# A change to a kernel

A Trainium2 kernel in Tile for eight cores. Each change is traced through the code before it is run; then its result is given, and at the end why.

## The inputs

From the reference program:

~~~python
kernel_name = 'mk_hybrid_d1_jaxref_r8_67dea5'
~~~

The reference program's inputs, by name, type and shape, before any split over the cores:

~~~text
L0_attn_a_x: bfloat16 [8, 512, 128]
L0_attn_a_Wi: bfloat16 [128, 512]
L0_attn_a_bi: bfloat16 [512]
L0_attn_a_Wx: bfloat16 [256, 384]
L0_attn_a_bx: bfloat16 [384]
L0_attn_a_Wdt: bfloat16 [64, 256]
L0_attn_a_bdt: bfloat16 [256]
L0_attn_a_A_log: bfloat16 [256, 64]
L0_attn_a_Dp: bfloat16 [256]
L0_attn_a_Wo: bfloat16 [256, 128]
L0_attn_a_bo: bfloat16 [128]
L0_attn_a_gamma: bfloat16 [128]
L0_attn_a_beta: bfloat16 [128]
L0_attn_b_Lambda_re: bfloat16 [64]
L0_attn_b_Lambda_im: bfloat16 [64]
L0_attn_b_B: bfloat16 [64, 128, 2]
L0_attn_b_C: bfloat16 [128, 64, 2]
L0_attn_b_D: bfloat16 [128]
L0_attn_b_log_step: bfloat16 [64, 1]
L0_ffn_Wg: bfloat16 [128, 8]
L0_ffn_W1: bfloat16 [8, 128, 256]
L0_ffn_W2: bfloat16 [8, 128, 256]
L0_ffn_W3: bfloat16 [8, 256, 128]
~~~

## The kernel

This version passes the check below.

~~~python
import math
import concourse.bass as bass
import concourse.tile as tile
from concourse import mybir
BF = mybir.dt.bfloat16
FP16 = mybir.dt.float16
F32 = mybir.dt.float32
I32 = mybir.dt.int32
ALU = mybir.AluOpType
ACT = mybir.ActivationFunctionType
L, D, DI, NS = 512, 128, 256, 64
NCH, CT = 4, 128
CHUNKS = ((0, 128), (128, 128), (256, 128), (384, 128))
SEG = 129
NAA = 4
UE = 16 * SEG
NE, HID = 8, 256
TWO_PI = 2.0 * math.pi
MAGIC = 12582912.0
def input_shard_spec():
    return {"L0_attn_a_x": (("core_a", "core_b", "hbm"), None, None)}
def kernel(tc, ins, outs):
    nc = tc.nc
    V, S, P, T, SY = nc.vector, nc.scalar, nc.gpsimd, nc.tensor, nc.sync
    g = {k[3:]: v for k, v in ins.items()}
    out = outs[0]
    from contextlib import ExitStack
    with ExitStack() as es, nc.allow_non_contiguous_dma(reason="small parameter loads"):
        cst = es.enter_context(tc.tile_pool(name="cst", bufs=1))
        big = es.enter_context(tc.tile_pool(name="big", bufs=2))
        dr = es.enter_context(tc.tile_pool(name="dr", bufs=1, space=bass.MemoryType.DRAM))
        psY = es.enter_context(tc.tile_pool(name="psY", bufs=2, space=bass.MemoryType.PSUM))
        psM = es.enter_context(tc.tile_pool(name="psM", bufs=6, space=bass.MemoryType.PSUM))
        def ct(shape, dt, name):
            return cst.tile(shape, dt, name=name)
        def mm_ps(shape=None, dt=F32):
            return psM.tile(shape or [128, 512], dt, name="psm")
        man = es.enter_context(tc.manual_schedule(engines={mybir.EngineType.Activation, mybir.EngineType.DVE,
                                                           mybir.EngineType.Pool, mybir.EngineType.PE, mybir.EngineType.SP}))
        x_sb = ct([128, NCH, D], BF, "x_sb")
        xr = g["attn_a_x"][0].rearrange("(c p) d -> p c d", p=128)
        wi = ct([128, 4 * 128], BF, "wi")
        wx = ct([128, 2, 384], BF, "wx")
        wdt = ct([64, DI], BF, "wdt")
        bi = ct([128, 4], BF, "bi")
        bx = ct([128, 3], BF, "bx")
        bxB = ct([64, 1], BF, "bxB")
        bdt = ct([128, 2], BF, "bdt")
        bdt2 = ct([128, 4], BF, "bdt2")
        dp = ct([128, 2], BF, "dp")
        alog = ct([128, 2, NS], BF, "alog")
        lp = ct([128, 3], BF, "lp")
        wo = ct([128, 2, D], BF, "wo")
        borow = ct([1, D], BF, "borow")
        gam = ct([128, D], BF, "gam")
        bet = ct([128, D], BF, "bet")
        dvec = ct([128, 1], BF, "dvec")
        w1 = ct([128, NE, HID], BF, "w1")
        w2 = ct([128, NE, HID], BF, "w2")
        w3 = ct([128, NE, 2, D], BF, "w3")
        wg = ct([128, NE], BF, "wg")
        bsb = ct([128, 2 * D], BF, "bsb")
        csb = ct([128, 2 * NS], BF, "csb")
        wof = ct([128, 2, D], F32, "wof")
        borf = ct([1, D], F32, "borf")
        onesf = ct([1, 128], F32, "onesf")
        def colvec(eng, t, src):
            eng.dma_start(out=t[:], in_=src[:].rearrange("(k p) -> p k", p=128))
        SY.dma_start(out=x_sb[:, 0:1, :], in_=xr[:, 0:1, :])
        S.dma_start(out=wi[:], in_=g["attn_a_Wi"][:, :])
        S.dma_start(out=wx[:], in_=g["attn_a_Wx"][:, :].rearrange("(k p) n -> p k n", p=128))
        colvec(SY, bi, g["attn_a_bi"])
        SY.dma_start(out=wdt[:], in_=g["attn_a_Wdt"][:, :])
        colvec(SY, bx, g["attn_a_bx"])
        colvec(SY, bdt, g["attn_a_bdt"])
        SY.dma_start(out=bxB[:], in_=g["attn_a_bx"][64:128].unsqueeze(1))
        for half in range(2):
            SY.dma_start(out=bdt2[64 * half:64 * half + 64, :], in_=g["attn_a_bdt"][:].rearrange("(b p) -> p b", p=64))
        SY.dma_start(out=x_sb[:, 1:4, :], in_=xr[:, 1:4, :])
        SY.dma_start(out=bet[:], in_=g["attn_a_beta"][:].unsqueeze(0).broadcast_to([128, D]))
        def tabs(name):
            S.preload_act_table_set(name)
        EXPT, SILU, SPLUS = "natural_log_exp_and_others", "silu_and_others", "softplus"
        ident = ct([128, 128], FP16, "ident")
        identf = ct([128, 128], F32, "identf")
        ones_f = ct([128, 128], BF, "ones_f")
        a_f = ct([128, 2, NS], F32, "a_f")
        DG0 = 32
        alog2 = ct([128, 4, NS], BF, "alog2")
        dgA = ct([128, 4, NS - DG0, 64], FP16, "dgA")
        dd = ct([128, 4, L], FP16, "dd")
        ident2 = ct([128, 64], FP16, "ident2")
        wdt2 = ct([64, 4, 2, 64], BF, "wdt2")
        V.memset(ones_f[:], 1.0)
        P.dma_start(out=alog[:], in_=g["attn_a_A_log"][:, :].rearrange("(h p) n -> p h n", p=128))
        P.affine_select(out=identf[:], in_=ones_f[:], pattern=[[-1, 128]], base=0, channel_multiplier=1,
                        compare_op=ALU.is_equal, fill=0.0)
        for half in range(2):
            P.dma_start(out=alog2[64 * half:64 * half + 64], in_=g["attn_a_A_log"][:, :].rearrange("(b p) n -> p b n", p=64))
        P.tensor_copy(out=ident[:], in_=identf[:])
        P.tensor_tensor(out=ident2[:], in0=ident[:, 0:64], in1=ident[:, 64:128], op=ALU.add)
        AAs = [ct([128, UE], F32, f"AA{i}") for i in range(NAA)]
        for a_ in AAs:
            P.memset(a_[:].rearrange("p (n t) -> p n t", t=SEG)[:, :, 0:1], 0.0)
        def sm(name, w=1):
            return ct([128, w], F32, "s5_" + name)
        lre, step, th, rho = sm("lre"), sm("step"), sm("th"), sm("rho")
        cs = sm("cs", 2)
        rrs = [sm("rr0"), sm("rr1")]
        xn = ct([128, NCH, D], F32, "xn")
        xb = ct([128, NCH, D], F32, "xb")
        delta = ct([128, 2, L], F32, "delta")
        u = ct([128, 2, L], F32, "u")
        g1 = ct([128, 2, L], F32, "g1")
        g2 = ct([128, 2, L], F32, "g2")
        bdram = dr.tile([NS, L], F32, name="bdram")
        outc = ct([128, NCH, D], BF, "outc")
        cy = ct([128, 2, NS], F32, "cy")
        xp = es.enter_context(tc.tile_pool(name="xp", bufs=3, reuse_waits="tile"))
        pro_es = ExitStack()
        pro = pro_es.enter_context(tc.tile_pool(name="pro", bufs=1))
        def pt(shape, dt, name):
            return pro.tile(shape, dt, name=name)
        mvs = pt([128, NCH, 2], F32, "mv")
        xnh = pt([128, L], FP16, "xnh")
        xnl = pt([128, L], FP16, "xnl")
        xs = pt([128, 2, L], F32, "xs")
        xsh = pt([128, 2, L], FP16, "xsh")
        xsl = pt([128, 2, L], FP16, "xsl")
        sres = pt([128, 2, L], F32, "sres")
        cf = pt([128, 2, L], F32, "cf")
        dB = pt([64, L], FP16, "dB")
        Bh = pt([64, CT], FP16, "Bh")
        Bl = pt([64, CT], FP16, "Bl")
        Bf = pt([64, L], F32, "Bf")
        eps = ct([128, 1], F32, "eps")
        V.memset(eps[:], 1e-5)
        def rstd(var, n):
            lv = xp.tile([128, n], F32, name=f"lv{n}")
            r = xp.tile([128, n], F32, name=f"rs{n}")
            S.activation(out=lv[:], in_=var, func=ACT.Ln, bias=eps[:])
            S.activation(out=r[:], in_=lv[:], func=ACT.Exp, scale=-0.5)
            return r
        def drain(*gs):
            for g_ in gs:
                for _ in g_:
                    pass
        def diag_build():
            a_2 = pt([128, 4, NS - DG0], F32, "a_2")
            a_hi = pt([128, 4, NS - DG0], FP16, "a_hi")
            a_s = pt([128, 4, NS - DG0], F32, "a_s")
            S.activation(out=a_2[:], in_=alog2[:, :, DG0:NS], func=ACT.Exp)
            yield
            P.tensor_scalar(out=a_2[:], in0=a_2[:], scalar1=-1.0, scalar2=-60000.0, op0=ALU.mult, op1=ALU.max)
            P.tensor_copy(out=a_hi[:], in_=a_2[:])
            P.tensor_copy(out=a_s[0:64], in_=a_hi[0:64])
            P.tensor_tensor(out=a_s[64:128], in0=a_2[64:128], in1=a_hi[64:128], op=ALU.subtract)
            yield
            W = 8
            for j in range(0, NS - DG0, W):
                for b in range(4):
                    P.tensor_tensor(out=dgA[:, b, j:j + W, :], in0=ident2[:].unsqueeze(1).broadcast_to([128, W, 64]),
                                    in1=a_s[:, b, j:j + W].unsqueeze(2).broadcast_to([128, W, 64]), op=ALU.mult)
                    if b % 2 == 1:
                        yield
        def p_inproj(blk, t0, n):
            ps = mm_ps([128, n])
            T.matmul(ps[:], wi[:, blk * 128:(blk + 1) * 128], xnh[:, t0:t0 + n], start=True, stop=False)
            T.matmul(ps[:], wi[:, blk * 128:(blk + 1) * 128], xnl[:, t0:t0 + n], start=False, stop=True)
            return ps
        def xdbl(lo, hi, t0, n):
            ps = mm_ps([128, n])
            i = 0
            for t_ in (xsh, xsl):
                for k in range(2):
                    T.matmul(ps[:hi - lo], wx[:, k, lo:hi], t_[:, k, t0:t0 + n], start=(i == 0), stop=(i == 3))
                    i += 1
            return ps
        def front(c0, n, extra_silu):
            t0, n_ = 128 * c0, 128 * n
            ts = slice(t0, t0 + n_)
            st = pt([128, n, 6], F32, f"st{c0}")
            for c in range(n):
                V.bn_stats(out=st[:, c, :], in_=x_sb[:, c0 + c, :])
            for c in range(n):
                V.bn_aggr(out=mvs[:, c0 + c, :], in_=st[:, c, :])
            if extra_silu:
                yield
            r = rstd(mvs[:, c0:c0 + n, 1], n)
            if extra_silu:
                yield
            else:
                S.activation(out=a_f[:], in_=alog[:], func=ACT.Exp)
                tabs(SILU)
            psT = mm_ps([128, n_])
            for c in range(n):
                V.tensor_scalar(out=xn[:, c0 + c, :], in0=x_sb[:, c0 + c, :], scalar1=mvs[:, c0 + c, 0:1], scalar2=r[:, c:c + 1],
                                op0=ALU.subtract, op1=ALU.mult)
                T.transpose(psT[:, c * 128:(c + 1) * 128], xn[:, c0 + c, :], identf[:])
            yield
            if extra_silu:
                S.activation(out=xnh[:, ts], in_=psT[:], func=ACT.Copy)
                yield
            else:
                V.tensor_copy(out=xnh[:, ts], in_=psT[:])
            V.tensor_tensor(out=xnl[:, ts], in0=psT[:], in1=xnh[:, ts], op=ALU.subtract)
            pss = [p_inproj(blk, t0, n_) for blk in range(2)]
            if not extra_silu:
                V.tensor_copy(out=wdt2[:], in_=wdt[:].rearrange("p (b m) -> p b m", b=4).unsqueeze(2).broadcast_to([64, 4, 2, 64]))
            yield
            if extra_silu:
                tabs(SILU)
            for blk in range(2):
                S.activation(out=xs[:, blk, ts], in_=pss[blk][:], func=ACT.Silu, bias=bi[:, blk:blk + 1])
            if extra_silu:
                for blk in range(2):
                    ps = p_inproj(2 + blk, 0, L)
                    S.activation(out=sres[:, blk, :], in_=ps[:], func=ACT.Silu, bias=bi[:, 2 + blk:3 + blk])
                for j in range(2):
                    S.activation(out=cs[:, j:j + 1], in_=rrs[j][:], func=ACT.Sin)
                tabs(EXPT)
            else:
                tabs(SPLUS)
            yield
            for blk in range(2):
                V.tensor_copy(out=xsh[:, blk, ts], in_=xs[:, blk, ts])
            for blk in range(2):
                V.tensor_tensor(out=xsl[:, blk, ts], in0=xs[:, blk, ts], in1=xsh[:, blk, ts], op=ALU.subtract)
            psd = xdbl(0, 64, t0, n_)
            psb = xdbl(64, 128, t0, n_)
            yield
            V.tensor_scalar(out=dB[:, ts], in0=psd[0:64, :], scalar1=bx[0:64, 0:1], scalar2=None, op0=ALU.add)
            S.activation(out=Bf[:, ts], in_=psb[0:64, :], func=ACT.Identity, bias=bxB[:])
            if not extra_silu:
                V.tensor_copy(out=Bh[:], in_=Bf[:, ts])
                V.tensor_tensor(out=Bl[:], in0=Bf[:, ts], in1=Bh[:], op=ALU.subtract)
            SY.dma_start(out=bdram[:, ts], in_=Bf[:, ts])
            psx = []
            for h in range(2):
                ps = mm_ps([128, n_])
                T.matmul(ps[:], wdt[:, h * 128:(h + 1) * 128], dB[:, ts], start=True, stop=True)
                psx.append(ps)
            if extra_silu:
                tabs(SPLUS)
            for h in range(2):
                S.activation(out=delta[:, h, ts], in_=psx[h][:], func=ACT.Softplus, bias=bdt[:, h:h + 1])
            for b in range(4):
                ps = mm_ps([128, n_])
                T.matmul(ps[:], wdt2[:, b].rearrange("p r m -> p (r m)"), dB[:, ts], start=True, stop=True)
                S.activation(out=dd[:, b, ts], in_=ps[:], func=ACT.Softplus, bias=bdt2[:, b:b + 1])
            tabs(EXPT)
            yield
            if extra_silu:
                yield
            for h in range(2):
                V.tensor_tensor(out=u[:, h, ts], in0=delta[:, h, ts], in1=xs[:, h, ts], op=ALU.mult)
        def late_loads():
            colvec(SY, dp, g["attn_a_Dp"])
            for half in range(2):
                ps_ = slice(64 * half, 64 * half + 64)
                SY.dma_start(out=lp[ps_, 0:1], in_=g["attn_b_Lambda_re"][:].unsqueeze(1))
                SY.dma_start(out=lp[ps_, 1:2], in_=g["attn_b_Lambda_im"][:].unsqueeze(1))
                SY.dma_start(out=lp[ps_, 2:3], in_=g["attn_b_log_step"][:, :])
            SY.dma_start(out=gam[:], in_=g["attn_a_gamma"][:].unsqueeze(0).broadcast_to([128, D]))
            SY.dma_start(out=dvec[:], in_=g["attn_b_D"][:].unsqueeze(1))
            SY.dma_start(out=borow[:], in_=g["attn_a_bo"][:].unsqueeze(0))
            SY.dma_start(out=wo[:], in_=g["attn_a_Wo"][:, :].rearrange("(k p) n -> p k n", p=128))
            for half in range(2):
                ps_ = slice(64 * half, 64 * half + 64)
                SY.dma_start(out=bsb[ps_, :], in_=g["attn_b_B"][:, :, :].rearrange("p h r -> p (h r)"))
            SY.dma_start(out=csb[:], in_=g["attn_b_C"][:, :, :].rearrange("h p r -> h (p r)"))
            SY.dma_start(out=wg[:], in_=g["ffn_Wg"][:, :])
        def w_loads():
            SY.dma_start(out=w1[:], in_=g["ffn_W1"][:, :, :].rearrange("e c h -> c e h"))
            SY.dma_start(out=w2[:], in_=g["ffn_W2"][:, :, :].rearrange("e c h -> c e h"))
            SY.dma_start(out=w3[:], in_=g["ffn_W3"][:, :, :].rearrange("e (b p) c -> p e b c", p=128))
        def angles():
            P.tensor_scalar(out=lre[:], in0=lp[:, 0:1], scalar1=-1e-4, scalar2=None, op0=ALU.min)
            S.activation(out=step[:], in_=lp[:, 2:3], func=ACT.Exp)
            yield
            S.activation(out=rho[:], in_=lre[:], func=ACT.Exp, scale=step[:])
            P.tensor_tensor(out=th[:], in0=lp[:, 1:2], in1=step[:], op=ALU.mult)
            for j, off in ((0, 0.25), (1, 0.0)):
                kk, rr = sm(f"kk{j}"), rrs[j]
                P.tensor_scalar(out=kk[:], in0=th[:], scalar1=1.0 / TWO_PI, scalar2=off, op0=ALU.mult, op1=ALU.add)
                P.tensor_scalar(out=kk[:], in0=kk[:], scalar1=MAGIC, scalar2=None, op0=ALU.add)
                P.tensor_scalar(out=kk[:], in0=kk[:], scalar1=-MAGIC, scalar2=None, op0=ALU.add)
                P.tensor_scalar(out=rr[:], in0=th[:], scalar1=off * TWO_PI, scalar2=None, op0=ALU.add)
                P.tensor_scalar(out=kk[:], in0=kk[:], scalar1=-TWO_PI, scalar2=None, op0=ALU.mult)
                P.tensor_tensor(out=rr[:], in0=rr[:], in1=kk[:], op=ALU.add)
                P.tensor_scalar(out=rr[:], in0=rr[:], scalar1=3.1415925, scalar2=-3.1415925, op0=ALU.min, op1=ALU.max)
        def late_prologue():
            for h in range(2):
                ps = xdbl(128 + 128 * h, 256 + 128 * h, 0, L)
                yield
                S.activation(out=cf[:, h, :], in_=ps[:], func=ACT.Identity, bias=bx[:, 1 + h:2 + h])
            yield
            for h in range(2):
                P.tensor_tensor(out=g1[:, h, :], in0=cf[:, h, :], in1=sres[:, h, :], op=ALU.mult)
                yield
            for h in range(2):
                V.scalar_tensor_tensor(out=g2[:, h, :], in0=xs[:, h, :], scalar=dp[:, h:h + 1], in1=sres[:, h, :],
                                       op0=ALU.mult, op1=ALU.mult)
                yield
            P.tensor_tensor(out=xb[:], in0=x_sb[:], in1=bet[:].unsqueeze(1).broadcast_to([128, NCH, D]), op=ALU.add)
            P.tensor_copy(out=wof[:], in_=wo[:])
            P.tensor_copy(out=borf[:], in_=borow[:])
            P.memset(onesf[:], 1.0)
        ubs, hhs, bosd, ypd, X = {}, {}, {}, {}, {}
        units = []
        for ci, (t0, n_) in enumerate(CHUNKS):
            nq = UE // (n_ + 1)
            for q in range(NS // nq):
                for h in range(2):
                    units.append((ci, t0, n_, nq, q * nq, h))
        NU = len(units)
        first_of = {}
        for i, x_ in enumerate(units):
            first_of.setdefault(x_[0], i)
        def v3(t, n_):
            return t[:].rearrange("p (n t) -> p n t", t=SEG)
        def bos_load(qi):
            ci, t0, n_, nq, n0, h = units[qi]
            t = big.tile([128, nq, n_], F32, name="bos")
            SY.dma_start(out=t[:], in_=bdram[n0:n0 + nq, t0:t0 + n_].unsqueeze(0).broadcast_to([128, nq, n_]))
            bosd[ci, n0] = t
        def halfrange(s):
            qi, p = s // 2, s % 2
            nq = units[qi][3]
            return qi, p, range(p * nq // 2, (p + 1) * nq // 2)
        def exps(s):
            if s >= 2 * NU:
                return
            qi, p, jr = halfrange(s)
            ci, t0, n_, nq, n0, h = units[qi]
            AA = AAs[qi % NAA]
            if n0 >= (DG0 if ci == 0 else 48):
                for j in range(jr[0], jr[-1] + 1, 4):
                    pe = mm_ps([128, 4, CT])
                    for m in range(4):
                        for s2 in range(2):
                            T.matmul(pe[64 * s2:64 * s2 + 64, m, :], dgA[:, 2 * h + s2, n0 - DG0 + j + m, :], dd[:, 2 * h + s2, t0:t0 + n_],
                                     start=True, stop=True)
                    S.activation(out=v3(AA, n_)[:, j:j + 4, 1:SEG], in_=pe[:], func=ACT.Exp)
                return
            for j in jr:
                S.activation(out=v3(AA, n_)[:, j, 1:SEG], in_=delta[:, h, t0:t0 + n_], func=ACT.Exp, scale=a_f[:, h, n0 + j:n0 + j + 1])
        bps = []
        def bcast_first():
            for j in range(4):
                ps = mm_ps([128, 4, 128])
                for m in range(4):
                    n = 4 * j + m
                    T.matmul(ps[:, m, :], ident[0:64, n:n + 1].broadcast_to([64, 128]), Bh[:], start=True, stop=False)
                    T.matmul(ps[:, m, :], ident[0:64, n:n + 1].broadcast_to([64, 128]), Bl[:], start=False, stop=True)
                bps.append(ps)
        def ubm(s):
            if s >= 2 * NU:
                return
            qi, p, jr = halfrange(s)
            ci, t0, n_, nq, n0, h = units[qi]
            if p == 0:
                ubs[qi] = big.tile([128, UE], F32, name="ub")
            ub = ubs[qi]
            uu = u[:, h, t0:t0 + n_].unsqueeze(1)
            a, b = jr[0], jr[-1] + 1
            if qi < 2:
                for j in range(2 * p, 2 * p + 2):
                    V.tensor_tensor(out=v3(ub, n_)[:, 4 * j:4 * j + 4, 1:SEG], in0=bps[j][:], in1=uu.broadcast_to([128, 4, n_]), op=ALU.mult)
            else:
                (V if qi < 3 else P).tensor_tensor(out=v3(ub, n_)[:, a:b, 1:SEG], in0=bosd[ci, n0][:, a:b, :], in1=uu.broadcast_to([128, b - a, n_]), op=ALU.mult)
            if p == 0:
                if ci > 0:
                    P.tensor_copy(out=v3(ub, n_)[:, :, 0], in_=cy[:, h, n0:n0 + nq])
                else:
                    (V if qi < 4 else P).memset(v3(ub, n_)[:, :, 0:1], 0.0)
        def scan(s, part=0, parts=1):
            qi, p, jr = halfrange(s)
            ci, t0, n_, nq, n0, h = units[qi]
            if p == 0 and part == 0:
                hhs[qi] = big.tile([128, UE], F32, name="hh")
            hh = hhs[qi]
            w = UE // 2 // parts
            sl = slice(p * UE // 2 + part * w, p * UE // 2 + (part + 1) * w)
            V.tensor_tensor_scan(out=hh[:, sl], data0=AAs[qi % NAA][:, sl], data1=ubs[qi][:, sl], initial=0.0, op0=ALU.mult, op1=ALU.add)
        def ymm(s, part=0, parts=1):
            if s < 0:
                return
            qi, p, jr = halfrange(s)
            ci, t0, n_, nq, n0, h = units[qi]
            hh = hhs[qi]
            a, b = jr[0], jr[-1] + 1
            k_ = len(jr) // parts
            jr = jr[part * k_:(part + 1) * k_]
            first = first_of[ci] == qi and p == 0 and part == 0
            last = p == 1 and (qi + 1 == NU or units[qi + 1][0] != ci)
            if first:
                yp = psY.tile([128, 2, 128], F32, name="yp")
                for k in range(n_ // 128):
                    ypd[t0 // 128 + k] = (yp, 128 * k)
            ypt = ypd[t0 // 128][0]
            if ci < NCH - 1 and p == 1 and part == parts - 1:
                P.tensor_copy(out=cy[:, h, n0:n0 + nq], in_=v3(hh, n_)[:, :, n_])
            for n in jr:
                T.matmul(ypt[:, h, 0:n_], identf[:], v3(hh, n_)[:, n, 1:SEG], start=(first and n == 0), stop=(last and n == nq - 1))
        def s5_consts(G):
            COS = ct([128, L], F32, "COS")
            SIN = ct([128, L], F32, "SIN")
            dgD = ct([128, 128], F32, "dgD")
            rho_t = ct([128, CT], F32, "rho_t")
            bbT = ct([128, 2, 128], F32, "bbT")
            ccT = ct([128, 2, 128], F32, "ccT")
            X["s5"] = (COS, SIN, bbT, ccT, dgD, rho_t)
            G.memset(COS[:, 0:1], 1.0)
            G.memset(SIN[:, 0:1], 0.0)
            cc = ct([128, 10, 2], F32, "s5_cc")
            G.tensor_copy(out=cc[:, 0, :], in_=cs[:])
            tq = ct([128, 2, 256], F32, "s5t")
            t3 = ct([128, 2], F32, "s5s")
            n_ = 1
            for k in range(9):
                ck, sk = cc[:, k, 0:1], cc[:, k, 1:2]
                S.activation(out=tq[:, 0, :n_], in_=SIN[:, :n_], func=ACT.Copy, scale=sk)
                S.activation(out=tq[:, 1, :n_], in_=COS[:, :n_], func=ACT.Copy, scale=sk)
                V.tensor_tensor(out=t3[:], in0=cc[:, k, :], in1=sk.broadcast_to([128, 2]), op=ALU.mult)
                yield
                V.scalar_tensor_tensor(out=COS[:, n_:2 * n_], in0=COS[:, :n_], scalar=ck, in1=tq[:, 0, :n_], op0=ALU.mult, op1=ALU.subtract)
                V.scalar_tensor_tensor(out=SIN[:, n_:2 * n_], in0=SIN[:, :n_], scalar=ck, in1=tq[:, 1, :n_], op0=ALU.mult, op1=ALU.add)
                V.scalar_tensor_tensor(out=cc[:, k + 1, 0:1], in0=ck, scalar=ck, in1=t3[:, 1:2], op0=ALU.mult, op1=ALU.subtract)
                V.tensor_tensor(out=cc[:, k + 1, 1:2], in0=t3[:, 0:1], in1=t3[:, 0:1], op=ALU.add)
                n_ *= 2
                yield
            fre, fim, nr, ni, den, t_ = sm("fre"), sm("fim"), sm("nr"), sm("ni"), sm("den"), sm("t_")
            lim = sm("lim")
            G.tensor_copy(out=lim[:], in_=lp[:, 1:2])
            G.tensor_tensor(out=nr[:], in0=cs[:, 0:1], in1=rho[:], op=ALU.mult)
            G.tensor_scalar(out=nr[:], in0=nr[:], scalar1=-1.0, scalar2=None, op0=ALU.add)
            G.tensor_tensor(out=ni[:], in0=cs[:, 1:2], in1=rho[:], op=ALU.mult)
            G.tensor_tensor(out=den[:], in0=lre[:], in1=lre[:], op=ALU.mult)
            G.tensor_tensor(out=t_[:], in0=lim[:], in1=lim[:], op=ALU.mult)
            G.tensor_tensor(out=den[:], in0=den[:], in1=t_[:], op=ALU.add)
            yield
            V.reciprocal(out=den[:], in_=den[:])
            yield
            t2 = sm("t2")
            G.tensor_tensor(out=t_[:], in0=ni[:], in1=lim[:], op=ALU.mult)
            G.tensor_tensor(out=t2[:], in0=nr[:], in1=lre[:], op=ALU.mult)
            G.tensor_tensor(out=fre[:], in0=t2[:], in1=t_[:], op=ALU.add)
            G.tensor_tensor(out=fre[:], in0=fre[:], in1=den[:], op=ALU.mult)
            G.tensor_tensor(out=t_[:], in0=nr[:], in1=lim[:], op=ALU.mult)
            G.tensor_tensor(out=t2[:], in0=ni[:], in1=lre[:], op=ALU.mult)
            G.tensor_tensor(out=fim[:], in0=t2[:], in1=t_[:], op=ALU.subtract)
            G.tensor_tensor(out=fim[:], in0=fim[:], in1=den[:], op=ALU.mult)
            co = ct([128, 4], F32, "s5_co")
            for ps_, cols in ((slice(0, 64), (fre, (fim, -1.0), fim, fre)), (slice(64, 128), (fim, fre, (fre, -1.0), fim))):
                for j, it in enumerate(cols):
                    if isinstance(it, tuple):
                        G.tensor_scalar(out=co[ps_, j:j + 1], in0=it[0][ps_, :], scalar1=it[1], scalar2=None, op0=ALU.mult)
                    else:
                        G.tensor_copy(out=co[ps_, j:j + 1], in_=it[ps_, :])
            yield
            b3 = bsb[:].rearrange("p (h r) -> p h r", r=2)
            psbb = mm_ps([128, 2, 128])
            bbs = []
            for j in range(2):
                t1 = ct([128, D], F32, f"s5b{j}")
                bb = ct([128, D], F32, f"s5bb{j}")
                V.tensor_scalar(out=t1[:], in0=b3[:, :, 0], scalar1=co[:, 2 * j:2 * j + 1], scalar2=None, op0=ALU.mult)
                V.scalar_tensor_tensor(out=bb[:], in0=b3[:, :, 1], scalar=co[:, 2 * j + 1:2 * j + 2], in1=t1[:], op0=ALU.mult, op1=ALU.add)
                T.transpose(psbb[:, j, :], bb[:], identf[:])
            yield
            yield
            V.tensor_copy(out=bbT[:], in_=psbb[:])
            c3 = csb[:].rearrange("h (p r) -> h p r", r=2)
            c2 = ct([128, 2, 2, NS], F32, "c2")
            G.tensor_copy(out=c2[:, 0, 0, :], in_=c3[:, :, 0])
            G.tensor_scalar(out=c2[:, 0, 1, :], in0=c3[:, :, 1], scalar1=-1.0, scalar2=None, op0=ALU.mult)
            G.tensor_copy(out=c2[:, 1, 0, :], in_=c2[:, 0, 1, :])
            G.tensor_scalar(out=c2[:, 1, 1, :], in0=c3[:, :, 0], scalar1=-1.0, scalar2=None, op0=ALU.mult)
            pscc = mm_ps([128, 2, 128])
            for j in range(2):
                T.transpose(pscc[:, j, :], c2[:, j].rearrange("p a n -> p (a n)"), identf[:])
            V.tensor_scalar(out=dgD[:], in0=identf[:], scalar1=dvec[:], scalar2=None, op0=ALU.mult)
            P.tensor_copy(out=rho_t[:], in_=rho[:].broadcast_to([128, CT]))
            yield
            yield
            V.tensor_copy(out=ccT[:], in_=pscc[:])
        def chain(cs_, E, late=False):
            nc_ = len(cs_)
            R = range(nc_)
            def wt(shape, dt, name):
                return [wk.tile(shape, dt, name=f"{name}{i}") for i in R]
            def xt(shape, dt, name):
                return [xp.tile(shape, dt, name=f"{name}{i}") for i in R]
            def stats(ts_):
                mv = xp.tile([128, nc_, 2], F32, name=f"mv_{nc_}")
                st = wk.tile([128, nc_, 6], F32, name=f"st_{nc_}")
                for i in R:
                    V.bn_stats(out=st[:, i, :], in_=ts_[i][:])
                for i in R:
                    V.bn_aggr(out=mv[:, i, :], in_=st[:, i, :])
                return mv
            def norm(ts_, mv, r, name):
                o = wt([128, D], F32, name)
                for i in R:
                    V.tensor_scalar(out=o[i][:], in0=ts_[i][:], scalar1=mv[:, i, 0:1], scalar2=r[:, i:i + 1], op0=ALU.subtract, op1=ALU.mult)
                return o
            def tsl(i):
                return slice(cs_[i] * CT, (cs_[i] + 1) * CT)
            y1 = wt([128, 2, CT], F32, "y1")
            for i in R:
                yp, off = ypd[cs_[i]]
                V.tensor_tensor(out=y1[i][:], in0=yp[:, :, off:off + 128], in1=g1[:, :, tsl(i)], op=ALU.mult)
            yield
            for i in R:
                E.tensor_tensor(out=y1[i][:], in0=y1[i][:], in1=g2[:, :, tsl(i)], op=ALU.add)
            pz = [mm_ps([128, D]) for i in R]
            for i in R:
                T.matmul(pz[i][:], onesf[:], borf[:], start=True, stop=False)
                for h in range(2):
                    T.matmul(pz[i][:], y1[i][:, h, :], wof[:, h, :], start=False, stop=(h == 1))
            yield
            yield
            z = xt([128, D], F32, "z")
            for i in R:
                V.tensor_tensor(out=z[i][:], in0=pz[i][:], in1=xn[:, cs_[i], :], op=ALU.add)
            mv = stats(z)
            yield
            r = rstd(mv[:, :, 1], nc_)
            if E is P:
                yield
            zn = norm(z, mv, r, "zn")
            yield
            x1 = xt([128, D], F32, "x1")
            for i in R:
                E.tensor_tensor(out=zn[i][:], in0=zn[i][:], in1=gam[:], op=ALU.mult)
                E.tensor_tensor(out=x1[i][:], in0=zn[i][:], in1=xb[:, cs_[i], :], op=ALU.add)
            yield
            X[cs_[0], 1] = x1
            mv = stats(x1)
            yield
            def ffn(xin, mv, k):
                r = rstd(mv[:, :, 1], nc_)
                tail = E is V
                if tail:
                    tabs(SILU)
                if E is P:
                    yield
                xf = norm(xin, mv, r, "xf")
                pst = [mm_ps([128, 128]) for i in R]
                for i in R:
                    T.transpose(pst[i][:], xf[i][:], identf[:])
                yield
                xh, xl = xt([128, 128], FP16, "xh"), xt([128, 128], FP16, "xl")
                for i in R:
                    V.tensor_copy(out=xh[i][:], in_=pst[i][:])
                    V.tensor_tensor(out=xl[i][:], in0=pst[i][:], in1=xh[i][:], op=ALU.subtract)
                psl = mm_ps([128, 2, NE])
                for i in R:
                    T.matmul(psl[:, i, :], xh[i][:], wg[:], start=(i == 0), stop=False)
                    T.matmul(psl[:, i, :], xl[i][:], wg[:], start=False, stop=(i == nc_ - 1))
                yield
                m8, lgm = xt([128, 8], F32, "m8"), xt([128, NE], F32, "lgm")
                th_, em, hd, wv = wt([128, NE], F32, "th"), xt([128, NE], F32, "em"), xt([128, 1], F32, "hd"), xt([128, NE], F32, "wv")
                V.max(out=m8[0][:], in_=psl[:, 0, :])
                V.tensor_scalar(out=lgm[0][:], in0=psl[:, 0, :], scalar1=m8[0][:, 0:1], scalar2=None, op0=ALU.subtract)
                V.tensor_scalar(out=hd[0][:], in0=m8[0][:, 0:1], scalar1=m8[0][:, 1:2], scalar2=0.5, op0=ALU.subtract, op1=ALU.mult)
                V.tensor_scalar(out=em[0][:], in0=psl[:, 0, :], scalar1=m8[0][:, 1:2], scalar2=0.5, op0=ALU.is_ge, op1=ALU.mult)
                def gate():
                    S.activation(out=th_[0][:], in_=lgm[0][:], func=ACT.Tanh, bias=hd[0][:])
                def weights():
                    V.scalar_tensor_tensor(out=wv[0][:], in0=th_[0][:], scalar=1.0, in1=em[0][:], op0=ALU.add, op1=ALU.mult)
                def mmj(w_, j):
                    pg = mm_ps()
                    for m in range(4):
                        e, b = 2 * j + m // 2, m % 2
                        T.matmul(pg[:, m * 128:(m + 1) * 128], w_[:, e, b * 128:(b + 1) * 128], xh[0][:], start=True, stop=(k == 3))
                        if k == 1:
                            T.matmul(pg[:, m * 128:(m + 1) * 128], w_[:, e, b * 128:(b + 1) * 128], xl[0][:], start=False, stop=True)
                    return pg
                if not tail:
                    hs_ = [mmj(w1, j) for j in range(4)]
                hid = wt([128, NE, 2, 128], FP16, "hid")
                se = wt([128, NE, D], FP16, "se")
                pso = {}
                i = 0
                def silu(j, psh):
                    if late and k == 3:
                        if j == 0:
                            X["shl"] = big.tile([128, 16, CT], F32, name="bos")
                        t = X["shl"][:, 4 * j:4 * j + 4, :].rearrange("p a t -> p (a t)")
                    else:
                        t = w1p.tile([128, 512], F32, name=f"sh{j}")[:]
                    S.activation(out=t, in_=psh[:], func=ACT.Silu)
                    return t
                def fin(j, t, psg):
                    V.tensor_tensor(out=hid[0][:, 2 * j:2 * j + 2].rearrange("p e b t -> p (e b t)"), in0=psg[:], in1=t, op=ALU.mult)
                def w3pair(j):
                    pe_ = mm_ps([128, 2, D])
                    for m in range(2):
                        for b in range(2):
                            T.matmul(pe_[:, m, :], hid[0][:, 2 * j + m, b, :], w3[:, 2 * j + m, b, :], start=(b == 0), stop=(b == 1))
                    return pe_
                def wspair(j, pe_):
                    t = se[0][:, 2 * j:2 * j + 2, :]
                    if j % 2 == 1:
                        V.tensor_tensor(out=t, in0=pe_[:], in1=wv[0][:, 2 * j:2 * j + 2].unsqueeze(2).broadcast_to([128, 2, D]), op=ALU.mult)
                    else:
                        for m in range(2):
                            S.activation(out=t[:, m, :], in_=pe_[:, m, :], func=ACT.Copy, scale=wv[0][:, 2 * j + m:2 * j + m + 1])
                def accpair(j):
                    if j == 0:
                        pso[0] = mm_ps([128, D])
                    for m in range(2):
                        T.matmul(pso[0][:], ident[:], se[0][:, 2 * j + m, :], start=(j == 0 and m == 0), stop=(j == 3 and m == 1))
                def w3mm(j):
                    pe_ = mm_ps([128, 4, D])
                    for m in range(4):
                        for b in range(2):
                            T.matmul(pe_[:, m, :], hid[0][:, 4 * j + m, b, :], w3[:, 4 * j + m, b, :], start=(b == 0), stop=(b == 1))
                    return pe_
                def wscale(j, pe_):
                    for m in range(4):
                        e = 4 * j + m
                        S.activation(out=se[0][:, e, :], in_=pe_[:, m, :], func=ACT.Copy, scale=wv[0][:, e:e + 1])
                def accmm(j):
                    if j == 0:
                        pso[0] = mm_ps([128, D])
                    for m in range(4):
                        e = 4 * j + m
                        T.matmul(pso[0][:], ident[:], se[0][:, e, :], start=(e == 0), stop=(e == NE - 1))
                if tail:
                    h0, g0 = mmj(w1, 0), mmj(w2, 0)
                    t0_ = silu(0, h0)
                    h1, g1_ = mmj(w1, 1), mmj(w2, 1)
                    t1_ = silu(1, h1)
                    gate()
                    fin(0, t0_, g0)
                    h2, g2_ = mmj(w1, 2), mmj(w2, 2)
                    t2_ = silu(2, h2)
                    fin(1, t1_, g1_)
                    weights()
                    h3, g3_ = mmj(w1, 3), mmj(w2, 3)
                    t3_ = silu(3, h3)
                    p0 = w3pair(0)
                    wspair(0, p0)
                    p1 = w3pair(1)
                    fin(2, t2_, g2_)
                    fin(3, t3_, g3_)
                    wspair(1, p1)
                    p2 = w3pair(2)
                    wspair(2, p2)
                    p3 = w3pair(3)
                    wspair(3, p3)
                    for j in range(4):
                        accpair(j)
                    if k == 1:
                        tabs(EXPT)
                else:
                    yield
                    inside = late and k == 3
                    if not inside:
                        tabs(SILU)
                    gate()
                    ts_ = [silu(j, hs_[j]) for j in range(4)]
                    if not inside:
                        tabs(EXPT)
                    if late and k == 3:
                        yield
                        gs = [mmj(w2, j) for j in range(2)]
                        yield
                        weights()
                        fin(0, ts_[0], gs[0])
                        gs.append(mmj(w2, 2))
                        yield
                        fin(1, ts_[1], gs[1])
                        gs.append(mmj(w2, 3))
                        pa = w3mm(0)
                        yield
                        fin(2, ts_[2], gs[2])
                        yield
                        fin(3, ts_[3], gs[3])
                        pb = w3mm(1)
                        yield
                        wscale(0, pa)
                        yield
                        V.tensor_tensor(out=se[0][:, 4:8, :], in0=pb[:], in1=wv[0][:, 4:8].unsqueeze(2).broadcast_to([128, 4, D]), op=ALU.mult)
                        yield
                        accmm(0)
                        accmm(1)
                        yield
                        V.tensor_tensor(out=outc[:, cs_[0], :], in0=pso[0][:], in1=xin[0][:], op=ALU.add)
                        return
                    gs = [mmj(w2, j) for j in range(2)]
                    yield
                    yield
                    weights()
                    for j in range(2):
                        fin(j, ts_[j], gs[j])
                    gs += [mmj(w2, j) for j in range(2, 4)]
                    pa = w3mm(0)
                    yield
                    for j in range(2, 4):
                        fin(j, ts_[j], gs[j])
                    wscale(0, pa)
                    pb = w3mm(1)
                    accmm(0)
                    yield
                    wscale(1, pb)
                    accmm(1)
                yield
                for i in R:
                    c = cs_[i]
                    if k == 1:
                        X[c, 2] = xp.tile([128, D], F32, name=f"x2{i}")
                        V.tensor_tensor(out=X[c, 2][:], in0=pso[i][:], in1=xin[i][:], op=ALU.add)
                    else:
                        V.tensor_tensor(out=outc[:, c, :], in0=pso[i][:], in1=xin[i][:], op=ALU.add)
            yield from ffn(x1, mv, 1)
            x2 = [X[c, 2] for c in cs_]
            mv = stats(x2)
            yield
            COS, SIN, bbT, ccT, dgD, rho_t = X["s5"]
            r = rstd(mv[:, :, 1], nc_)
            if E is P:
                yield
            un = norm(x2, mv, r, "un")
            pst = [mm_ps([128, 128]) for i in R]
            for i in R:
                T.transpose(pst[i][:], un[i][:], identf[:])
            yield
            unT = wt([128, 128], F32, "unT")
            for i in R:
                if E is P:
                    S.activation(out=unT[i][:], in_=pst[i][:], func=ACT.Copy)
                else:
                    V.tensor_copy(out=unT[i][:], in_=pst[i][:])
            psv = [mm_ps([128, 2, CT]) for i in R]
            for i in R:
                for j in range(2):
                    T.matmul(psv[i][:, j, :], bbT[:, j, :], unT[i][:], start=True, stop=True)
            yield
            v1, v2 = wt([128, CT], F32, "v1"), wt([128, CT], F32, "v2")
            for i in R:
                V.tensor_tensor(out=v1[i][:], in0=psv[i][:, 0, :], in1=COS[:, tsl(i)], op=ALU.mult)
                V.tensor_tensor(out=v2[i][:], in0=psv[i][:, 1, :], in1=SIN[:, tsl(i)], op=ALU.mult)
            yield
            for i in R:
                E.tensor_tensor(out=v1[i][:], in0=v1[i][:], in1=v2[i][:], op=ALU.add)
            yield
            zc = wt([128, 2, CT], F32, "zc")
            for i in R:
                zz = xp.tile([128, CT], F32, name="zz")
                V.tensor_tensor_scan(out=zz[:], data0=rho_t[:], data1=v1[i][:],
                                     initial=(0.0 if cs_[i] == 0 else X["zz"][:, CT - 1:CT]), op0=ALU.mult, op1=ALU.add)
                X["zz"] = zz
                P.tensor_tensor(out=zc[i][:, 0, :], in0=zz[:], in1=COS[:, tsl(i)], op=ALU.mult)
                E.tensor_tensor(out=zc[i][:, 1, :], in0=zz[:], in1=SIN[:, tsl(i)], op=ALU.mult)
            psy = [mm_ps([128, D]) for i in R]
            for i in R:
                T.matmul(psy[i][:], unT[i][:], dgD[:], start=True, stop=False)
                for j in range(2):
                    T.matmul(psy[i][:], zc[i][:, j, :], ccT[:, j, :], start=False, stop=(j == 1))
            yield
            yield
            x3 = xt([128, D], F32, "x3")
            for i in R:
                V.tensor_tensor(out=x3[i][:], in0=psy[i][:], in1=x2[i][:], op=ALU.add)
            mv = stats(x3)
            yield
            yield from ffn(x3, mv, 3)
        gens = []
        def advance(newest=False):
            for g_ in list(gens[-1:] if newest else gens):
                try:
                    next(g_)
                except StopIteration:
                    gens.remove(g_)
        tabs(EXPT)
        drain(front(0, 1, False))
        drain(diag_build())
        V.tensor_scalar(out=a_f[:], in0=a_f[:], scalar1=-1.0, scalar2=-60000.0, op0=ALU.mult, op1=ALU.max)
        bcast_first()
        bos_load(2)
        ubm(0)
        exps(0)
        late_loads()
        ubm(1)
        exps(1)
        bos_load(4)
        w_loads()
        def second():
            yield from front(1, 3, True)
            yield from late_prologue()
        starts = {1: [second], 4: [angles], 10: [lambda: s5_consts(P)], 17: [lambda: chain([0], P)], 33: [lambda: chain([1], P)], 49: [lambda: chain([2], P, True)]}
        for s_ in range(2 * NU):
            if s_ == 15:
                pro_es.close()
                w1p = es.enter_context(tc.tile_pool(name="w1p", bufs=1, reuse_waits="tile"))
                wk = es.enter_context(tc.tile_pool(name="wk", bufs=2, reuse_waits="tile"))
            for mk in starts.get(s_, []):
                gens.append(mk())
            advance()
            if s_ == 0:
                for k_ in range(2, 4):
                    exps(k_)
            exps(s_ + 4)
            if s_ + 2 >= 6:
                ubm(s_ + 2)
            if s_ < 48:
                scan(s_)
                if s_ < 4:
                    ubm(s_ + 2)
            else:
                scan(s_, 0, 2)
                ymm(s_ - 1, 1, 2)
                if 48 < s_ < 63:
                    advance(True)
                scan(s_, 1, 2)
                ymm(s_, 0, 2)
            if s_ < 48:
                ymm(s_ - 1)
                if s_ == 47:
                    ymm(47, 0, 2)
            if s_ % 4 == 2 and s_ >= 6 and s_ // 2 + 3 < NU:
                bos_load(s_ // 2 + 3)
        ymm(2 * NU - 1, 1, 2)
        ca, cb = gens
        c3 = chain([3], V)
        def run(order):
            for ch in order.split():
                if ch[0] == "W":
                    ps = mm_ps()
                    for _ in range(int(ch[1:])):
                        T.matmul(ps[:], wi[:, 0:128], wi[:], start=True, stop=True)
                    continue
                g_ = {"A": ca, "B": cb, "C": c3}[ch[0]]
                for _ in range(int(ch[1:] or 1)):
                    next(g_, None)
        run("A2 C2 A C2 B C3 A C B A W1 C W1")
        every = ct([128, 8, 2, D], BF, "every")
        every2 = ct([128, 8, D], BF, "every2")
        every3 = ct([128, 8, D], BF, "every3")
        with tc.collective(replica_groups=[list(range(8))], shared_outs=[every[:], every2[:], every3[:]], sems=3) as ccx:
            r0, r1, r2 = ccx.sems
            ccx.remote_dma_broadcast_einops(every[:].rearrange("p r c d -> p r (c d)"), outc[:, 0:2, :].rearrange("p c d -> p (c d)"),
                                            remote_sem=r0, repeat="R p f -> S p R f")
            run("C C B W2 C B C B2 C C C2 B B W4 C B C B C B")
            ccx.remote_dma_broadcast_einops(every2[:], outc[:, 2, :], remote_sem=r1, repeat="R p f -> S p R f")
            drain(c3)
            ccx.remote_dma_broadcast_einops(every3[:], outc[:, 3, :], remote_sem=r2, repeat="R p f -> S p R f")
            ccx.wait_inc(r0, 16, acquire=[every[:]])
            ccx.wait_inc(r1, 16, acquire=[every2[:]])
            ccx.wait_inc(r2, 16, acquire=[every3[:]])
        for r in range(8):
            SY.dma_start(out=out[r].rearrange("(c p) d -> p c d", p=128)[:, 0:2, :], in_=every[:, r])
        for r in range(2):
            SY.dma_start(out=out[4 * r:4 * r + 4, 256:384, :].rearrange("r p d -> p r d"), in_=every2[:, 4 * r:4 * r + 4, :])
        for r in range(2):
            S.dma_start(out=out[4 * r:4 * r + 4, 384:512, :].rearrange("r p d -> p r d"), in_=every3[:, 4 * r:4 * r + 4, :])
~~~

## The check

Each version is built for the chip and then run in the instruction-level simulator with its race detector on. The run must end, and the outputs must be finite and agree with the reference within bounds. A version can fail by a data race, a semaphore race, a deadlock, NaN or inf, wrong values, a read of memory that it has not written, or a refusal by the build. The simulator fills memory that was never written with NaN and refuses most reads of bytes that still belong to an earlier tile. Tile gives a tile its slot at its first write; tiles of one tag take their slots in the order in which the code first writes them, while other ready work may be reordered; a deadlock over slots is found when the kernel is built. The race detector takes semaphore waits and drains, with what follows from them, as order. Queue order serves between TensorE's matmuls and transposes, except in the row-tile case below; on another engine it does not order a compute instruction's write after an earlier compute instruction's read, whatever the distance. It also counts as data races, when nothing orders them, two engines on one PSUM bank and 32-partition quadrant, reads included; two matmuls from different row tiles of one tiling mode into one bank and quadrant; and two Pool instructions in which different Q7 cores both read or both write the same 16 partitions, the cores being counted from each operand's start partition. A wait on an engine's compute instruction covers its earlier compute instructions. Most reads of SBUF or PSUM bytes last written under another tensor's name are refused, padding included.

## Change 1, to the kernel above

~~~diff
--- before.py
+++ after.py
@@ -184,10 +184,9 @@
                 V.bn_stats(out=st[:, c, :], in_=x_sb[:, c0 + c, :])
             for c in range(n):
                 V.bn_aggr(out=mvs[:, c0 + c, :], in_=st[:, c, :])
-            if extra_silu:
-                yield
             r = rstd(mvs[:, c0:c0 + n, 1], n)
             if extra_silu:
+                yield
                 yield
             else:
                 S.activation(out=a_f[:], in_=alog[:], func=ACT.Exp)
~~~

### Trace

1. The diff has one hunk, in `front`. For `extra_silu` true, the `yield` that stood between the `bn_aggr` loop and `r = rstd(...)` is removed, and a second `yield` is added after `rstd`. For `extra_silu` false nothing changes. The total yield count of `front(1, 3, True)` stays the same. The buffers touched are `mvs`, the `xp` tags `lv3` and `rs3`, and the position of two Scalar activations (Ln, Exp) in the Activation queue.

2. Which loop trip moves? `second` starts at `s_ == 1`. Before: trip 1 ran the stats, trip 2 ran `rstd`, trip 3 ran psT, `tensor_scalar` and transposes. After: trip 1 runs stats and `rstd`, trip 2 runs nothing (resumes at the first yield, stops at the second), trip 3 runs psT. So only `rstd` moves, from `advance()` of trip 2 to `advance()` of trip 1. Later segments stay on their trips, so `late_prologue`, `pro_es.close()` at 15 and the `angles` start at 4 are unmoved.

3. Data order: does `rstd` read `mvs[:, 1:4, 1]` after its write? `V.bn_aggr(out=mvs[:, c0 + c, :], ...)` is traced just before in the same segment. Tile tracks the read-after-write and emits a semaphore from DVE to Activation. The Activation queue then waits on DVE's bn_aggr at trip 1. `eps` is memset earlier. Closed by the bn_aggr line preceding the `S.activation`.

4. Could that new wait close a cycle under the manual schedule, where each engine's queue keeps code order? The Activation queue before trip 1's `rstd` holds: `exps(0)`, `exps(1)`, from trip 0 `exps(2)`, `exps(3)`, `exps(4)`. DVE before bn_stats holds: `ubm(0)`, `ubm(1)`, and trip 0's `scan(0)`, `ubm(2)`. `scan(0)` needs `exps(0)` and `ubm(0)`; both precede. `ubm(2)` is qi 1, `bps` from PE, and a new `ub` slot, second of two. bn_stats needs `x_sb[:, 1:4]` from SP, loaded at the start. Nothing on DVE up to bn_aggr needs an Activation instruction later than `rstd`. The wait is satisfiable.

5. Do SP loads stand in the way? `SY.dma_start(out=x_sb[:, 1:4, :], ...)` precedes `bos_load(2)`, `late_loads`, `bos_load(4)`, `w_loads`; it waits on nothing later. Closed.

6. Slots: `lv3` and `rs3` are tags of pool `xp` with `bufs=3`. Are they used elsewhere with n = 3? Chains use `nc_` = 1, giving `lv1`, `rs1`; `front(0, 1)` also uses `lv1`, `rs1`. So `lv3` and `rs3` have one tile each. First write order within their tags cannot change. SBUF size: a slot is allocated at first write; `xp` was entered before `pro`, and `lv3` was present either way, so the total is unchanged. `st1` in `pro` is likewise unchanged.

7. Reader of `r`: trip 3's `V.tensor_scalar(... scalar2=r[:, c:c + 1])`. It remains after the Exp, with Tile's semaphore from Activation to DVE. The `rs3` tile lives across trips, and the tag has no second tile. Release follows the last accessor.

8. PSUM: `rstd` allocates no `psm`. The order of `mm_ps` calls: trip 3's psT stays after trip 2's `exps`, so the order in which the `psm` tiles take their slots is the same. `exps(4)` to `exps(6)` for qi 2 and 3: with NQ = 16, n0 = 0, 16, 32, 48 in pairs; qi 4 is the first with n0 = 32, at s = 8, emitted at `s_` = 4. Nothing moves there.

9. Activation tables: which set is active at trip 1? `front(0)` ends with `tabs(EXPT)`, set `natural_log_exp_and_others`; `diag_build` uses Exp only, and `exps` Exp. The Trainium skill's ScalarE page says that set holds both exp and ln. `tabs(SILU)` for `extra_silu` comes at a later segment than psT. So Ln and Exp at trip 1 see the right set, as at trip 2. Values are the same.

10. Generator edge: does an empty segment break `advance`? `next(g_)` simply returns at the second yield; no StopIteration. The `if/else` syntax is intact: `if extra_silu: yield; yield; else: ...`. The function is still a generator, and `drain(front(0, 1, False))` meets neither yield.

11. Other hazards: `rstd` moved ahead of trip 1's `exps(5)` and trip 2's stretch up to its `advance()`, including `scan(1)` and `ubm(3)`. These touch AA, `ub`, `hh`, not `mvs` or `lv3`. `mvs[:, 0, :]` was consumed by `front(0)`, a different column. No new write-after-read arises.

12. Weighing: the only moved work is two small Activation instructions, one trip earlier, costing at most some stall. The riskiest new access is Ln's read of `mvs[:, 1:4, 1]` straight after `bn_aggr`; Tile's dependency from the `V.bn_aggr(out=mvs[:, c0 + c, :]...)` line closes it, and step 4 shows the wait has no cycle. The forecast is a pass.

Verdict before the run: it passes the check (chance of passing: 96 in 100).

### Result

The version passed the check.

## Why change 1 passed

A near version read memory that it had not written, or went out of bounds:

~~~text
concourse.bass_interp.WorkerFailure: Worker process crashed during simulation: 1 (exit code 1), 2 (exit code 1), 3 (exit code 1), 4 (exit code 1), 5 (exit code 1), 6 (exit code 1), 7 (exit code 1), 8 (exit code 1)
Worker 1 raised RuntimeError: Attempt to read data for sbuf tensor s5_rr0_177 (id: 50) accessed memory that's uninitialized
(The other workers' errors are in this exception's `raised`, and on stderr.)
~~~

From that version to this one:

~~~diff
--- before.py
+++ after.py
@@ -188,4 +188,5 @@
             if extra_silu:
                 yield
+                yield
             else:
                 S.activation(out=a_f[:], in_=alog[:], func=ACT.Exp)
~~~

The fragile place is the trip on which `front(1, 3, True)` reaches `S.activation(out=cs[:, j:j + 1], in_=rrs[j][:], func=ACT.Sin)`. Its input `rrs` is written by `angles`, started at `s_ == 4`: that generator stops at its own `yield`, so the writes of `rr` are issued on its second advance, at `s_ == 5`. `second` starts at `s_ == 1` and stands ahead of it in `gens`.

With two yields after `rstd`, `second` runs `rstd` at 1, nothing at 2, psT at 3, the `xnh` copy at 4, `xnl` at 5 and the Sin at 6, one trip after `rr` is written. This is the passing kernel's schedule too, except that `rstd` ran there at 2.

The near version lacks the second `yield`. Everything after `rstd` comes one trip earlier, so the Sin is issued at 5, before `angles` is advanced in that trip. Its message names the tile: `s5_rr0_177` "accessed memory that's uninitialized". The rule comes from the code and that message: a read traced before its writer has no write to depend on. The near version's behaviour on a chip was not run.

The trace in hindsight. The forecast was right. Step 2 decided it: it counts the yields, finds that only `rstd` moves, and says later segments and the `angles` start stay on their trips. That is the fact that keeps the kernel right, but no step names the Sin, `rrs`, or the one-trip margin between `angles` at 5 and the Sin at 6. Step 12 gives the riskiest access as Ln's read of `mvs`, while the near version broke at the Sin's read. Step 11 misplaces `scan(1)` and `ubm(3)`: the loop issues them in trip 1, after `exps(5)`, and nothing stands in trip 2 before its `advance()`; its conclusion holds all the same. The pass settles step 4's question of a cycle for this build. No step rests on left-out lines.

To carry over. When a `yield` is moved or dropped in a generator advanced once per loop trip, recount the trip of every later segment and compare each of its reads with the trip, and the place in the advance order, of the other generator that writes those bytes.
